# A change to a kernel

A Trainium2 kernel in raw Bass. Each change is traced through the code before it is run; then its result is given, and at the end why.

## The inputs

The reference program's inputs, by name, type and shape:

~~~text
x: float32 [6250, 256]
src: int32 [100000]
dst: int32 [100000]
edge_weight: float32 [100000]
L0_mix_Wqkv: float32 [768, 256]
L0_mix_bqkv: float32 [768]
L0_mix_Wproj: float32 [256, 256]
L0_mix_bproj: float32 [256]
L0_mix_temperature: float32 [1, 8, 1, 1]
L0_ffn_gate_w: float32 [256, 16]
L0_ffn_gate_b: float32 [16]
L0_ffn_w1: float32 [16, 256, 512]
L0_ffn_b1: float32 [16, 512]
L0_ffn_w2: float32 [16, 512, 256]
L0_ffn_b2: float32 [16, 256]
L0_ffn_gamma: float32 [256]
L0_ffn_beta: float32 [256]
~~~

## The kernel

This version passes the check below. Parts that the changes do not touch are left out, as marked.

~~~python
from contextlib import ExitStack
import concourse.bass as bass
from concourse import mybir
ALU = mybir.AluOpType
ACT = mybir.ActivationFunctionType
AX = mybir.AxisListType
F32 = mybir.dt.float32
I32 = mybir.dt.int32
BF16 = mybir.dt.bfloat16
U32 = mybir.dt.uint32
P = 128
N = 6250
E = 100000
C = 256
H, D = 8, 32
X = 16
F = 512
FC = F // P
NT = 50
NP = NT * P
EB = 8
GB = 12
NBK = 49
CT = 16
# ... lines 25 to 27 left out
NB = 104
NRB = NB * EB // 64
assert NRB * 64 == NB * EB
DUMMY = 1024 * P
SPREAD = (N - P) // (P - 1)
assert SPREAD * (P - 1) + P - 1 < N
CW = CT * P + P
WID = NBK * CT
TG = 112
NTG = WID // TG
assert TG * NTG == WID and TG % CT == 0
BEND = [7, 14, 21, 28, 35, 42, 47, 49]
# ... lines 40 to 47 stand in the diff
QB = 4
NQB = (NK + QB - 1) // QB
# ... lines 50 to 64 stand in the diff
U = 5
NU = NT // U
R = NP + P
ZW = C + 4
FT = 113
FTL = FT + 4
assert FT >= (2 * NK * P + X * (P - 1)) // P and FT % 4 == 1
# ... lines 72 to 86 left out
def gap_edges(z):
    first, n = first_edge(z), first_edge(z + 1) - first_edge(z)
    cut = [first + -(-i * n // GAPS) for i in range(GAPS + 1)]
    return [range(cut[i], cut[i + 1]) for i in range(GAPS)]
def finish_edges(i):
    return range(KP + sum(FINS[:i]), KP + sum(FINS[:i + 1]))
def pair_order():
    order = [("edge", e) for e in range(QP)]
    for z in range(2 * NQB):
        for i, gap in enumerate(gap_edges(z)):
            if i < 2 and z and z % 2 == 0:
                order.append(("proj", QB * (z // 2 - 1) + 2 * i))
            order += [("edge", e) for e in gap]
    order.append(("proj", NK - 1))
# ... lines 101 to 122 stand in the diff
            last = 1 - (last if unit is None else unit)
            side[what, i] = last
            need[what, i] = held[last]
        held[side[what, i]] = ADDS[p + 1]
        if what == "edge":
            unit = None if sums(what, i) else side[what, i]
    return side, need
SIDE, OPEN = banks()
def program(nc, x, srcT, dstT, wT, wqkvT, bqkv, wprojT, bproj, temp, gate_w, gate_b, w1, b1T, w2, b2,
            gamma, beta, out):
    with ExitStack() as ctx:
        def sb(name, shape, dt=F32):
            return ctx.enter_context(nc.sbuf_tensor(name, shape, dt))
        def sem(name):
            return ctx.enter_context(nc.semaphore(name))
# ... lines 138 to 144 left out
        rec_dram = nc.dram_tensor("rec_dram", [2 * LW, 1], I32).ap()
# ... lines 146 to 149 left out
        ident = sb("ident", [P, P])
# ... lines 151 to 176 left out
        def part(shape, dt=F32):
            n = 1
            for k in shape[1:]:
                n *= k
            a = big[:, used[0]:used[0] + n]
            used[0] += n
            if dt != F32:
                a = a.bitcast(dt)
            if len(shape) == 3:
                a = a.rearrange("p (a b) -> p a b", a=shape[1])
            if len(shape) == 4:
                a = a.rearrange("p (a b c) -> p a b c", a=shape[1], b=shape[2])
            return a
# ... lines 190 to 202 left out
        dstA = part([P, NB * EB], I32)
        locA = part([P, NB * EB])
        wA = part([P, NB * EB])
        iotaP = part([P, P])
# ... lines 207 to 244 left out
        wd = [wdA[:, k, :] for k in range(2 * EB)]
        gx = [part([P, C]) for k in range(GB)]
# ... lines 247 to 250 left out
        rg = [part([P, P]) for _ in range(NRB)]
# ... lines 252 to 286 left out
        brun = part([P, 8, NBK])
        offs = part([P, 2, 7])
        jsel = part([P, NBK])
# ... lines 290 to 296 stand in the diff
        off = part([P, 1])
        pidx = part([P, 1])
        hi64 = part([P, 1])
# ... lines 300 to 303 left out
        tailw = part([P, 1])
        gbase = part([P, 7])
        p16I = part([P, 1], I32)
# ... lines 307 to 321 stand in the diff
        used[0] = late0
        srcI = part([P, ET], I32)
        dstI = part([P, ET], I32)
        bktI = part([P, ET], I32)
        locI = part([P, ET], I32)
        assert used[0] <= ROW0
# ... lines 328 to 331 left out
        selI = ohs0[:, 1536:2048].rearrange("p (s i) -> p s i", s=16)
        w1s = big[:, 0:X * 1024].rearrange("p (e c f) -> p e c f", e=X, c=2)
        w2s = big[:, X * 1024:2 * X * 1024].rearrange("p (e c f) -> p e c f", e=X, c=FC)
# ... lines 335 to 341 stand in the diff
        xT = [mid[:, 4096 + C * k:4096 + C * (k + 1)].rearrange("p (c n) -> p c n", c=2) for k in range(2)]
        oT = [oT0, [mid[:, 4096 + 512 * k:4608 + 512 * k] for k in range(2)]]
        feat = [[kk[k].rearrange("p h s d -> p (h s d)")[:, 512 * h:512 * (h + 1)] for h in range(4)] for k in range(2)]
        zt5 = [mid[:, o:o + U * ZW].rearrange("p (u c) -> p u c", u=U) for o in (2528, 3828, 0)]
        pad0 = mid[:, 4200:4200 + ZW]
        spread = big[:, ROW0 + 44 * C:ROW0 + 48 * C].bitcast(I32)
# ... lines 348 to 354 stand in the diff
        idf = sb("idf", [P, U, 2])
        ranks = late[:, 512:912].rearrange("p (k n) -> p k n", k=5)
        oh = [ranks[:, k, :].rearrange("p (u e) -> p u e", u=U) for k in range(2)]
# ... lines 358 to 360 left out
        idxz = [sb(f"idxz{k}", [P, U, 2], I32) for k in range(3)]
        padrow = mid[:, 2264:2264 + ZW]
# ... lines 363 to 386 left out
        bank = [ctx.enter_context(nc.psum_tensor(f"bank{k}", [P, 512], F32)) for k in range(4)]
        bqk = ctx.enter_context(nc.psum_tensor("bqk", [P, 1024], F32))
        b67 = ctx.enter_context(nc.psum_tensor("b67", [P, 1024], F32))
        b6, b7 = b67[:, 0:512], b67[:, 512:1024]
        ps_xT = bqk[:, 3 * C:4 * C]
        ps_csum = bank[0][:]
        ps_pair = [b6, b7]
        ps_rank = [bqk[:, 0:WID], b67[:, 0:WID]]
        ps_tt = bank[2][0:TG, 0:NTG]
# ... lines 396 to 402 stand in the diff
        ps_X = bqk[:, 512:1024]
        ps_zT = [b6[:, 0:C], b7[:, 0:C]]
        ps_lg = [bank[0][:, 0:U * X], bank[3][:, 0:U * X]]
# ... lines 406 to 436 left out
        s_idxr = sem("s_idxr")
        s_rg = sems("s_rg", (NRB + 1) // 2)
        s_rect = sem("s_rect")
        s_recs = sem("s_recs")
        s_bkt = sem("s_bkt")
        s_bktT = sem("s_bktT")
        s_bktld = sem("s_bktld")
        s_add = sem("s_add")
        s_off = sem("s_off")
# ... lines 446 to 456 left out
        s_gath = sems("s_gath", GB // 2)
# ... lines 458 to 543 left out
        def _(sp):
# ... lines 545 to 554 left out
            sp.dma_start(rec_dram[LW:LW + DUMMY, :].rearrange("(p r) o -> p (r o)", p=P),
                         zero[:, 0:DUMMY // P].bitcast(I32)).then_inc(s_rz, 16)
# ... lines 557 to 560 left out
            sp.dma_start(rec_dram[0:DUMMY, :].rearrange("(p r) o -> p (r o)", p=P), spread).then_inc(s_rz, 16)
            def store_sorted(c):
                sp.wait_ge(s_foldS, c + 1)
                sp.dma_start(sort_dram[c * 2 * CW:(c + 1) * 2 * CW, :].rearrange("(w r) o -> w (r o)", w=2)[:, 0:CT * P]
                             .rearrange("w (c s) -> w c s", c=CT),
                             permC[c % 2][0:32, :].bitcast(I32)).then_inc(s_sort[c % 2], 16)
# ... lines 567 to 571 left out
            for c in range(NCH):
# ... lines 573 to 582 left out
                if c == 2 * NU + 2:
                    for k in range(2):
                        sp.dma_start(sum_dram[k][NP:NP + P, :], zero[:, 0:C]).then_inc(s_zz, 16)
                    sp.dma_start(z_dram[X * R:, :].rearrange("(r p) c -> p r c", p=P),
                                 pad0.unsqueeze(1).broadcast_to([P, 20, ZW])).then_inc(s_pz, 16)
# ... lines 588 to 595 left out
            sp.wait_ge(s_add, ADDS[PAIRS])
# ... lines 597 to 617 left out
            def load_b2(t, k):
                ex = sp.value_load(expI[0:1, ds(t, 1)], min_val=0, max_val=X - 1)
                sp.dma_start(b2t[k], bass.AP(tensor=b2.tensor, offset=b2.offset + ex * C, ap=[[0, P], [1, C]])).then_inc(s_b2in[k], 16)
# ... lines 621 to 651 left out
        def _(pool):
            n = [0]
            def done(ins):
                n[0] += 1
                ins.then_inc(s_const, 1)
            def masked(t, pattern, op, base, cm, fill, also=None):
                pool.wait_ge(s_const, n[0])
                done(pool.affine_select(out=t, in_=t, pattern=pattern, compare_op=op, fill=fill, base=base,
                                        channel_multiplier=cm))
# ... lines 661 to 663 left out
            done(pool.memset(ident[:], 0.0))
            done(pool.memset(upper[:], 1.0))
            done(pool.memset(ones[:], 1.0))
            done(pool.memset(blk, 1.0))
            done(pool.memset(vmask, 1.0))
            done(pool.iota(iota16[:], [[1, X]], base=0, channel_multiplier=0, allow_small_or_imprecise_dtypes=True))
            done(pool.iota(base16[:], [[R, X]], base=0, channel_multiplier=0, allow_small_or_imprecise_dtypes=True))
            done(pool.iota(iotaP, [[1, P]], base=0, channel_multiplier=0, allow_small_or_imprecise_dtypes=True))
# ... lines 672 to 678 stand in the diff
            done(pool.iota(bselI, [[-(TG // CT), NTG], [1, NBK]], base=0, channel_multiplier=0, allow_small_or_imprecise_dtypes=True))
            masked(ident[:], [[-1, P]], ALU.not_equal, 0, 1, 1.0)
            masked(upper[:], [[1, P]], ALU.is_gt, 0, -1, 0.0)
            masked(triF, [[1, TG]], ALU.is_gt, 0, -1, 0.0)
            assert n[0] == NFIRST
            masked(hi64, [[0, 1]], ALU.is_ge, 63, -1, 1.0)
# ... lines 685 to 702 left out
            pool.iota(tailz[0:64, :].bitcast(I32), [[SPREAD * P, P]], base=0, channel_multiplier=P).then_inc(s_tailm, 1)
            pool.memset(tailz[64:P, :], 0.0).then_inc(s_tailm, 1)
            pool.wait_ge(s_tailm, 2)
            def fetch_batch(m):
                k, end = m % 2, BEND[m]
                first = BEND[m - 1] if m else 0
                pool.wait_ge(s_idxs, m + 1)
                for c in range(first, end):
# ... lines 711 to 713 left out
                    pool.indirect_dma_start(out=win[7 * k + c - first].bitcast(I32), out_offset=None, in_=sort_dram,
                                            in_offset=bass.IndirectOffsetOnAxis(ap=idxg[k][:, c - first:c - first + 1], axis=0)
                                            ).then_inc(s_win[c - first], 16)
            def move(c):
# ... lines 718 to 722 left out
                pool.indirect_dma_start(out=rec_dram, in_=win[7 * (m % 2) + j].bitcast(I32), in_offset=None,
                                        out_offset=bass.IndirectOffsetOnAxis(ap=idxs[m % 2][:, j:j + 1], axis=0)
                                        ).then_inc(s_scat, 16)
            last = len(BEND) - 1
# ... lines 727 to 730 left out
            fetch_batch(last)
            for c in range(BEND[last - 1] - 2, NCH):
                move(c)
            pool.wait_ge(s_idxt, 1)
            pool.wait_ge(s_scat, 16 * NCH)
            pool.indirect_dma_start(out=rec_dram, in_=tailz.bitcast(I32), in_offset=None,
                                    out_offset=bass.IndirectOffsetOnAxis(ap=idxt[:, 0:1], axis=0)
                                    ).then_inc(s_scat, 16)
# ... lines 739 to 756 stand in the diff
                pool.sem_inc(s_here, 1)
                for j in range(unit_tiles(u)):
                    for m in range(2):
                        pool.indirect_dma_start(out=z_dram, in_=zt5[k][:, j, :], in_offset=None,
                                                out_offset=bass.IndirectOffsetOnAxis(ap=idxz[k][:, j, m:m + 1], axis=0)
# ... lines 762 to 764 left out
            pool.iota(thr, [[P, NT]], base=0, channel_multiplier=0, allow_small_or_imprecise_dtypes=True).then_inc(s_dz, 1)
            pool.iota(tau, [[1, FTL]], base=0, channel_multiplier=0, allow_small_or_imprecise_dtypes=True).then_inc(s_dz, 1)
            pool.wait_ge(s_dz, 3)
            pool.iota(padrow[:, C:C + 1], [[0, 1]], base=NP, channel_multiplier=1, allow_small_or_imprecise_dtypes=True).then_inc(s_dz, 1)
# ... lines 769 to 773 left out
            for t in range(FT):
# ... lines 775 to 777 left out
                pool.indirect_dma_start(out=sum_dram[t % 2], in_=yo[t % 4], in_offset=None,
                                        out_offset=bass.IndirectOffsetOnAxis(ap=idxy[t % 4][:, 0:1], axis=0),
                                        compute_op=ALU.add).then_inc(s_ysc[t % 4], 16)
                if 4 <= t < 4 + NK:
                    mine = acc[:, t - 4, :]
                    pool.tensor_tensor(mine, mine, beta_b[:], ALU.add).then_inc(s_xb, 1)
            pool.wait_ge(s_gb, 32)
            for u in range(NU):
                pool.wait_ge(s_fn, u + 1)
                n = unit_tiles(u)
                pool.tensor_tensor(zc[u][:, 0:n, :], zc[u][:, 0:n, :], gamma_b.unsqueeze(1).broadcast_to([P, n, C]), ALU.mult).then_inc(s_gm, 1)
        @block.scalar
        def _(act):
# ... lines 791 to 816 left out
            def sort_totals(c):
# ... lines 818 to 820 left out
                act.activation(ttS[c % 2][0:TG, 0:NTG], ps_tt, ACT.Copy).then_inc(s_ttS, 1)
            def sort_table(c):
# ... lines 823 to 826 left out
                act.activation(ntab[m % 2][:, c - (BEND[m - 1] if m else 0), :], ps_tot, ACT.Copy).then_inc(s_totS, 1)
            def sort_perm(c):
# ... lines 829 to 831 left out
                act.activation(perm4[c % 2], ps_perm, ACT.Copy).then_inc(s_perm4, 1)
            def sort_fold(c):
# ... lines 834 to 836 left out
                act.activation(permC[c % 2][0:32, :], ps_fold, ACT.Copy).then_inc(s_foldS, 1)
            def sort_slots(c):
# ... lines 839 to 845 left out
                mine = ohs[c % 2][:, 0:OHA, :]
                act.activation(mine, mine, ACT.Relu, scale=-1.0, bias=ones[:, 0:1]).then_inc(s_oha, 1)
            sort_totals(0)
            sort_table(0)
            for i, (lo, hi) in enumerate(((0, 512), (512, 3 * C))):
                act.wait_ge(s_csum, i + 1)
                act.activation(wshift[:, lo:hi], ps_csum[:, 0:hi - lo], ACT.Copy, scale=-1.0 / C).then_inc(s_csumS, 1)
            act.activation(bqkv_b, bqkv_b, ACT.Copy, scale=1.0 / C).then_inc(s_csumS, 1)
# ... lines 854 to 869 left out
            def offsets(q):
                if 4 * q < 2 * EP:
                    if 4 * q >= 2 * EB:
# ... lines 873 to 879 stand in the diff
            def key_turn(s):
                k = s % 2
                if s >= SKIP:
# ... lines 883 to 888 left out
                act.activation(sq, bqk[:, 0:2 * C], ACT.Square).then_inc(s_sq, 1)
                if s:
                    act.wait_ge(s_kd, s)
                act.activation(qkvb, bqk[:, C:2 * C], ACT.Copy).then_inc(s_qk, 1)
                act.activation(rows[:, s, :], bqk[:, 0:C], ACT.Copy).then_inc(s_qk, 1)
                if s >= 2:
                    act.wait_ge(s_acc, s - 1)
                act.activation(vb[k], bqk[:, 2 * C:3 * C], ACT.Copy).then_inc(s_vb, 1)
                answer(NORM_ASKS + s, nrm, ss[:, H:2 * H], ACT.Sqrt, scale=SCALE ** -2)
                act.activation(nrmq[:, s, :], ss[:, 0:H], ACT.Sqrt, scale=SCALE ** -2).then_inc(s_nq, 1)
# ... lines 899 to 905 left out
                act.activation(kx[k][:, :, 1 + P:KX].rearrange("p a (h d) -> p a h d", h=4), kh, ACT.Square).then_inc(s_kx, 1)
# ... lines 907 to 909 left out
            for s in range(NK):
                if s == SKIP:
                    offsets(0)
                    offsets(1)
# ... lines 914 to 920 stand in the diff
                        offsets(e // 2 + 2)
            def turn_q(z):
                n = P * width(z // 2)
# ... lines 924 to 927 left out
                act.activation(qT[z % 2][:, 0:n], ps_X[:, 0:n], ACT.Copy)
                act.activation(sqq[z % 2][:, 0:n], ps_X[:, 0:n], ACT.Square).then_inc(s_qTc, 1)
            def query_half(z):
                n = P * width(z // 2)
                mine = [e // 2 + 2 for e in range(first_edge(z), first_edge(z + 1)) if e % 2 == 0]
                def features(g):
                    for h in range(4):
# ... lines 935 to 938 left out
                        act.activation(feat[g % 2][h][:, 0:n], bank[h][:, 0:n], ACT.Square).then_inc(s_feat, 1)
# ... lines 940 to 977 left out
            def gate_turn(u):
                for j in range(unit_tiles(u)):
                    g = (U * (u % 2) + j) % 2
                    act.wait_ge(s_zTp, u * U + j + 1)
                    act.activation(zT[g], ps_zT[g].rearrange("p (c n) -> p c n", c=2), ACT.Copy).then_inc(s_zT, 1)
# ... lines 983 to 994 left out
            def evac_zT(t, k):
                act.wait_ge(f_zT, t + 1)
                act.activation(zT[k % 2], ps_zT[k % 2].rearrange("p (c n) -> p c n", c=2), ACT.Copy).then_inc(f_zTe, 1)
            def weigh(t, k):
                act.wait_ge(f_yo, t + 3)
                act.wait_ge(f_meta, t + 1)
                act.activation(yo[k], yo[k], ACT.Copy, scale=wslot[k][:]).then_inc(f_ys, 1)
            def expert(t, k, more=True):
                ex = act.value_load(expI[0:1, ds(t, 1)], min_val=0, max_val=X - 1)
                act.wait_ge(f_hT, t + 1)
                for c in range(FC):
                    a = act.activation(hT[k % 2][:, c, :], ps_hT[k % 2][:, c * P:(c + 1) * P], ACT.Relu,
                                       bias=b1c[:, ds(ex * FC + c, 1)])
# ... lines 1008 to 1039 left out
        def _(v):
            n = [0]
            base = [0]
            def mark(ins):
                n[0] += 1
                ins.then_inc(s_dve, 1)
                return base[0] + n[0]
            def need(k):
                v.wait_ge(s_dve, k)
            def join():
                v.wait_ge(s_dve, base[0] + n[0])
            def link(ins):
                mark(ins)
                join()
# ... lines 1054 to 1097 left out
            def places(m):
                k = m % 2
                first = BEND[m - 1] if m else 0
                w = BEND[m] - first
                v.wait_ge(s_totS, BEND[m])
                if m:
                    at = mark(v.tensor_copy(brun[:, 0, :], brun[:, BEND[m - 1] - (BEND[m - 2] if m > 1 else 0), :]))
                    need(at)
                N_ = ntab[k][:, 0:w, 0:NBK]
                S_ = ntab[k][:, 0:w, NBK:2 * NBK]
                at = mark(v.tensor_scalar(cupI[:, 0:w, :], N_, 127.0, None, ALU.add))
                run = mark(v.tensor_tensor(brun[:, 1, :], brun[:, 0, :], N_[:, 0, :], ALU.add))
                need(at)
                at = mark(v.tensor_scalar(ncolI[:, 0:w, :], cupI[:, 0:w, :], 7, None, ALU.arith_shift_right))
# ... lines 1112 to 1116 left out
                at = mark(v.tensor_tensor_scan(cend[:, 0:w, :].rearrange("p j b -> p (j b)"),
# ... lines 1118 to 1124 left out
                at = mark(v.tensor_tensor(cbeg[:, 0:w, :], cend[:, 0:w, :], ncolI[:, 0:w, :], ALU.subtract))
# ... lines 1126 to 1132 left out
                at = mark(v.scalar_tensor_tensor(out=vsel[:, 0:w, :], in0=cbeg[:, 0:w, :], scalar=-float(P), in1=brun[:, 0:w, :],
# ... lines 1134 to 1140 left out
                at = mark(v.tensor_tensor(vsel[:, 0:w, :], vsel[:, 0:w, :], msel[:, 0:w, :], ALU.mult))
                need(at)
                mark(v.tensor_reduce(offs[:, 0, 0:w], usel[:, 0:w, :], AX.X, ALU.add))
                at = mark(v.tensor_reduce(offs[:, 1, 0:w], vsel[:, 0:w, :], AX.X, ALU.add))
# ... lines 1145 to 1147 left out
                at = mark(v.scalar_tensor_tensor(out=idxg[k][:, 0:w], in0=offs[:, 0, 0:w], scalar=float(first * 2 * CW),
# ... lines 1149 to 1152 left out
            def sort_chunk(c):
# ... lines 1154 to 1161 left out
                at = mark(v.tensor_scalar(pkI[:, 1, :], rawI, 127, None, ALU.bitwise_and))
# ... lines 1163 to 1169 left out
                at = mark(v.tensor_tensor(hit, iotaC.unsqueeze(1).broadcast_to([P, CT, CT]),
# ... lines 1171 to 1183 left out
            def sort_setup():
# ... lines 1185 to 1207 left out
                mark(v.scalar_tensor_tensor(out=packed, in0=dstI, scalar=float(P), in1=locI, op0=ALU.mult, op1=ALU.add))
                mark(v.tensor_scalar(brun[:, 0, :], iotaP[:, 0:NBK], float(CAP), float(DUMMY), ALU.mult, ALU.add))
                mark(v.tensor_scalar(bbase, iotaP[:, 0:NBK], float(CAP), float(DUMMY), ALU.mult, ALU.add))
                mark(v.tensor_scalar(wordo, hi64, float(LW), None, ALU.mult))
# ... lines 1212 to 1220 stand in the diff
                mark(v.memset(reset[:, :, 0:1], 0.0))
                mark(v.tensor_scalar(colp128, colp, float(P), None, ALU.mult))
# ... lines 1223 to 1233 stand in the diff
                mark(v.tensor_tensor(sel.rearrange("p g f -> p (g f)"), wrapF.rearrange("p s i -> p (s i)"),
                                     selI.rearrange("p s i -> p (s i)"), ALU.add))
                join()
            def sort_finish():
                last = brun[:, BEND[-1] - BEND[-2], :]
# ... lines 1239 to 1276 stand in the diff
                    v.wait_ge(s_rect, g + 1)
                    mark(v.tensor_copy(wA[:, cols], ps_rec[g % 2][:, 64:P]))
                    if g:
                        v.wait_ge(s_recs, g)
                    link(v.tensor_copy(rpk[:], ps_rec[g % 2][:, 0:64]))
                    link(v.tensor_scalar(dstA[:, cols], rpk[:], 7, None, ALU.arith_shift_right))
                    link(v.tensor_scalar(rpk[:], rpk[:], 127, None, ALU.bitwise_and))
                    v.tensor_copy(locA[:, cols], rpk[:]).then_inc(s_recs, 1)
            def qrow(t):
                return flat(rows[:, ds(t, 1), :])
            def weights(q):
                if 4 * q < 2 * EP:
# ... lines 1289 to 1306 stand in the diff
                link(v.tensor_tensor(mine, mine, bprojE.unsqueeze(1).broadcast_to([P, width(b), C]), ALU.add))
            def collect_proj(i):
                p = ORDER["proj", i]
                v.wait_ge(s_pair, p + 1)
                for j in range(min(2, NK - i)):
                    v.wait_ge(s_add, ADDS[p] + j)
                    v.tensor_tensor(tile(i + j), tile(i + j), ps_pair[SIDE["proj", i]][:, C * j:C * (j + 1)], ALU.add).then_inc(s_add, 1)
            def edge(e):
# ... lines 1315 to 1357 left out
            def finish_moments():
# ... lines 1359 to 1372 left out
                for a in range(2):
                    at = ling[a]
# ... lines 1375 to 1399 left out
            def scale_queries(b):
# ... lines 1401 to 1404 left out
                mine = rows[:, QB * b:QB * b + w, :].rearrange("p t (h d) -> p (t h) d", d=D)
                v.tensor_tensor(mine, mine, by.rearrange("p t h -> p (t h)").unsqueeze(2).broadcast_to([P, w * H, D]), ALU.mult).then_inc(s_qr, 1)
# ... lines 1407 to 1455 left out
            def gate_back(u):
# ... lines 1457 to 1470 left out
                v.tensor_tensor(df[:, 0:n], m8[:, 0:n, 1], m8[:, 0:n, 0], ALU.subtract).then_inc(s_df, 1)
# ... lines 1472 to 1534 left out
            v.wait_ge(s_bktld, 1)
# ... lines 1536 to 1545 left out
            v.wait_ge(s_add, ADDS[PAIRS])
# ... lines 1547 to 1625 left out
        def _(pe):
# ... lines 1627 to 1635 left out
            def rank(c):
# ... lines 1637 to 1643 left out
                for g in range(NTG):
                    held = ttS[k][0:TG, g:g + 1].broadcast_to([TG, P])
# ... lines 1646 to 1689 left out
                    rank(c + 1)
                if c:
                    fold(c - 1)
                permute(c)
# ... lines 1694 to 1707 stand in the diff
                    if e % 2 == 0 and j == 0:
# ... lines 1709 to 1719 stand in the diff
                b = i // QB
                pe.wait_ge(s_o, 2 * b + 2)
                if OPEN["proj", i]:
                    pe.wait_ge(s_add, OPEN["proj", i])
                for j in range(min(2, NK - i)):
                    cols = slice(P * (i + j - QB * b), P * (i + j - QB * b + 1))
# ... lines 1726 to 1729 left out
            def moments(s, part_):
# ... lines 1731 to 1735 left out
                if part_ < 2:
                    for j in range(4):
                        h = 4 * part_ + j
                        pe.matmul(bank[part_][D * j:D * (j + 1), :], vb[k][:, D * h:D * (h + 1)],
                                  kk[k][:, h].rearrange("p s i -> p (s i)"), start=(s == 0), stop=(s == NK - 1),
                                  skip_group_check=True)
                else:
                    for c in range(2):
                        pe.matmul(bank[2 + c][:, 0:KX], vb[k][:, P * c:P * (c + 1)], kx[k][:, c, :], start=(s == 0), stop=False,
                                  skip_group_check=True)
# ... lines 1746 to 1782 left out
            pe.wait_ge(s_pos, NCH)
            turn_xn(0)
            project_in(0)
# ... lines 1786 to 1792 stand in the diff
                key_turn(s)
                if s == 0:
                    turn_table()
            pe.wait_ge(s_bktld, 1)
# ... lines 1797 to 1836 left out
            def answer(z, g):
# ... lines 1838 to 1842 left out
                for h in range(4):
                    pe.matmul(ps_Y[D * h:D * (h + 1), 0:n], m2T[c][:, g, D * h:D * (h + 1)], feat[g % 2][h][:, 0:n],
                                  start=(g == 0), stop=(g == 3), skip_group_check=True).then_inc(s_ym, 1)
# ... lines 1846 to 1907 left out
            def rank(u):
                n = unit_tiles(u)
                mine = ps_rk[:, 0:n * X]
# ... lines 1911 to 1914 left out
                for j in range(n - 1):
                    later = n - 1 - j
                    a = pe.matmul(ps_rk[:, (j + 1) * X:n * X].rearrange("p (u e) -> p u e", u=later), ones[:],
                                  cc[:, j:j + 1, :].broadcast_to([P, later, X]), start=False, stop=(j == n - 2),
                                  skip_group_check=True)
# ... lines 1920 to 1994 left out
~~~

## The check

Each version is built for the chip and then run in the instruction-level simulator with its race detector on. The run must end, and the outputs must be finite and agree with the reference within bounds. A version can fail by a data race, a semaphore race, a deadlock, NaN or inf, wrong values, a read of memory that it has not written, or a refusal by the build. The simulator fills memory that was never written with NaN and refuses most reads of bytes that still belong to an earlier tile. The race detector takes semaphore waits and drains, with what follows from them, as order. Queue order serves between TensorE's matmuls and transposes, except in the row-tile case below; on another engine it does not order a compute instruction's write after an earlier compute instruction's read, whatever the distance. It also counts as data races, when nothing orders them, two engines on one PSUM bank and 32-partition quadrant, reads included; two matmuls from different row tiles of one tiling mode into one bank and quadrant; and two Pool instructions in which different Q7 cores both read or both write the same 16 partitions, the cores being counted from each operand's start partition. A wait on an engine's compute instruction covers its earlier compute instructions. Most reads of SBUF or PSUM bytes last written under another tensor's name are refused, padding included.

## Change 1, to the kernel above

~~~diff
--- before.py
+++ after.py
@@ -40,8 +40,9 @@
 OHA = 6
 CAP = (ET + 4) * P
 LW = DUMMY + NBK * CAP
-ROWS = 1 << 16
-assert (DUMMY + NBK * CAP) // P < ROWS and NBK * ROWS + ROWS < 1 << 24 and DUMMY // P >= 2 * (NB * EB // 2) + 128
+ROWS = 1 << 17
+HP = P // 2
+assert (DUMMY + NBK * CAP) // HP < ROWS and NBK * ROWS + ROWS < 1 << 24 and DUMMY // HP >= 2 * NB * EB + 2 * P
 BIG = 16384
 DW = 48
 NK = NBK
@@ -50,15 +51,17 @@
 SKIP = 3
 KE = 4
 KP = (NK - SKIP) * KE
-EP = 416
-assert EP % 2 == 0 and 2 * EP <= NB * EB and 2 * EP * P >= E + NBK * (P - 1)
-TILES = -(-E // P)
-OCTS, QUADS, PAIRED = (-(-(TILES - k * NBK) // (k + 1)) * (k + 1) // 2 for k in (7, 3, 1))
-assert OCTS % 4 == 0 and (QUADS - OCTS) % 2 == 0
+EP = 404
+HALVES = -(-E // HP)
+assert EP % 2 == 0 and 2 * EP <= NB * EB and 4 * EP >= HALVES + NBK - 1
+OCTS, QUADS, PAIRED, SOLO = (-(-(HALVES - k * NBK) // (k + 1)) * (k + 1) // 4 for k in (15, 7, 3, 1))
+assert OCTS % 4 == 0 and (QUADS - OCTS) % 2 == 0 and QUADS % 2 == 0 and PAIRED % 2 == 0 and SOLO % 2 == 0
+HG = 2 * SOLO // 64
+FRG = NRB + NRB - HG
 FINS = (4, 2, 2, 2)
 QP = KP + sum(FINS)
-PERS = (9, 9)
-ENT = 4 * NBK
+PERS = (9, 8)
+ENT = 5 * NBK
 SCALE = float(D) ** 0.25
 EPS_N = 1e-12
 EPS_LN = 1e-5
@@ -101,22 +104,40 @@
     return {what: i for i, what in enumerate(order)}
 ORDER = pair_order()
 PAIRS = len(ORDER)
-def unit_edges(e):
+def listed():
+    order = list(range(QP))
+    units = [[e for e in range(u, u + 4) if e >= QP] for u in range(QP - QP % 4, OCTS, 4)]
+    units += [[e, e + 1] for e in range(OCTS, PAIRED, 2)]
+    rest = [[e, e + 1] for e in range(PAIRED, EP, 2)]
+    for i, unit in enumerate(units):
+        order += unit
+        for more in rest[i * len(rest) // len(units):(i + 1) * len(rest) // len(units)]:
+            order += more
+    assert sorted(order) == list(range(EP))
+    return order
+LISTED = listed()
+def unit_edges(i):
+    e = LISTED[i]
     n = 4 if e < OCTS else 2 if e < QUADS else 1
-    first = e - (e - (0 if e < OCTS else OCTS)) % n
+    first = i - (e - (0 if e < OCTS else OCTS)) % n
     return range(first, first + n)
 def sums(what, i):
     if what == "proj":
         return min(2, NK - i)
     if i != unit_edges(i)[-1]:
         return 0
-    return 1 if i < PAIRED else 2
+    return 1 if LISTED[i] < PAIRED else 2 if LISTED[i] < SOLO else 4
 ADDS = [0]
 for each in ORDER:
     ADDS.append(ADDS[-1] + sums(*each))
 def banks():
     side, need, held, last, unit = {}, {}, [0, 0], 1, None
     for p, (what, i) in enumerate(ORDER):
+        if what == "edge" and LISTED[i] >= SOLO:
+            assert unit is None
+            side[what, i], need[what, i], last = 0, held[:], 1
+            held = [ADDS[p] + 2, ADDS[p + 1]]
+            continue
         if what == "edge" and i != unit_edges(i)[0]:
             side[what, i] = unit
         else:
@@ -290,7 +311,6 @@
         fsel = part([P, NBK])
         bbase = part([P, NBK])
         fcupI = part([P, NBK], I32)
-        fncolI = part([P, ENT], I32)
         fend = part([P, ENT])
         fbeg = part([P, ENT])
         frow = part([P, ENT])
@@ -307,15 +327,15 @@
         p16 = part([P, 1])
         pidxI = part([P, 1], I32)
         pm32 = part([P, 1])
-        colj = part([P, NRB])
-        rowj = part([P, NRB])
-        row13 = part([P, NRB])
-        bk13 = part([P, NRB], I32)
-        pk13 = part([P, NRB], I32)
+        colj = part([P, FRG])
+        rowj = part([P, FRG])
+        row13 = part([P, FRG])
+        bk13 = part([P, FRG], I32)
+        pk13 = part([P, FRG], I32)
         bval = part([P, NBK])
         rpk = sb("rpk", [P, 64], I32)
         assert used[0] <= ROW0, used[0]
-        idxr = sb("idxr", [P, NRB], I32)
+        idxr = sb("idxr", [P, NRB + NRB - HG], I32)
         idxg = [sb(f"idxg{k}", [P, 7], I32) for k in range(2)]
         idxs = [sb(f"idxs{k}", [P, 7], I32) for k in range(2)]
         idxt = sb("idxt", [P, 1], I32)
@@ -335,7 +355,8 @@
         mid = sb("mid", [P, 5128])
         zero = mid[:, 0:U * C]
         ohs[1] = mid[:, 1280:1280 + CT * P].rearrange("p (t s) -> p t s", t=CT)
-        bktM = mid[0:64, 0:NB * EB].rearrange("p (g n) -> p g n", g=NRB)
+        fncolI = mid[:, 3328:3328 + ENT].bitcast(I32)
+        bktM = mid[0:64, 0:64 * FRG].rearrange("p (g n) -> p g n", g=FRG)
         wrapF = mid[:, 3328:3840].rearrange("p (s i) -> p s i", s=16)
         bselI = mid[:, 3840:3840 + NTG * NBK].rearrange("p (g b) -> p g b", g=NTG)
         kk = [kk0, mid[:, 0:4096].rearrange("p (h s d) -> p h s d", h=H, s=16)]
@@ -348,7 +369,7 @@
         late = sb("late", [P, 912])
         zT = [late[:, 2 * P * k:2 * P * (k + 1)].rearrange("p (c n) -> p c n", c=2) for k in range(2)]
         wshift = late[:, 0:3 * C]
-        tileB = late[0:1, 0:NB * EB].bitcast(I32)
+        tileB = late[0:1, 0:2 * EP + 2 * (EP - SOLO)].bitcast(I32)
         lg = sb("lg", [P, U, X])
         m8 = sb("m8", [P, U, 8])
         i8 = sb("i8", [P, U, 8], U32)
@@ -396,7 +417,7 @@
         ps_tot = bank[3][:, 0:2 * NBK]
         ps_perm = bank[0][:, 0:P]
         ps_fold = bank[1][0:32, 0:P]
-        ps_bkt = b67[0:1, 0:NB * EB]
+        ps_bkt = b67[0:1, 0:64 * FRG]
         ps_rec = [(b6, b7)[k][:, 0:P] for k in range(2)]
         ps_bp = bank[1][:, 0:C]
         ps_Y = bqk[:, 0:512]
@@ -672,7 +693,7 @@
             done(pool.iota(iotaBf, [[1, NBK], [0, CT]], base=0, channel_multiplier=0, allow_small_or_imprecise_dtypes=True))
             done(pool.iota(pidx, [[0, 1]], base=0, channel_multiplier=1, allow_small_or_imprecise_dtypes=True))
             done(pool.iota(pidxI, [[0, 1]], base=0, channel_multiplier=1))
-            done(pool.iota(colj, [[64, NRB]], base=0, channel_multiplier=1, allow_small_or_imprecise_dtypes=True))
+            done(pool.iota(colj[:, 0:NRB], [[64, NRB]], base=0, channel_multiplier=1, allow_small_or_imprecise_dtypes=True))
             done(pool.memset(hi64, 0.0))
             done(pool.memset(triF, 1.0))
             done(pool.iota(iotaC, [[1, CT]], base=BIG // P, channel_multiplier=0, allow_small_or_imprecise_dtypes=True))
@@ -739,18 +760,28 @@
             pool.wait_ge(s_idxr, 1)
             pool.wait_ge(s_scat, 16 * (NCH + 1))
             rec_rows = rec_dram.rearrange("(l r) o -> l (r o)", r=P)
-            for g in range(NRB):
+            rec_halves = rec_dram.rearrange("(l r) o -> l (r o)", r=HP)
+            for g in range(HG):
                 pool.indirect_dma_start(out=rg[g].bitcast(I32), out_offset=None, in_=rec_rows,
                                         in_offset=bass.IndirectOffsetOnAxis(ap=idxr[:, g:g + 1], axis=0)
                                         ).then_inc(s_rg[g // 2], 16)
+            for g in range(HG, NRB):
+                for k in range(2):
+                    at = g + k * (NRB - HG)
+                    pool.indirect_dma_start(out=rg[g][:, HP * k:HP * (k + 1)].bitcast(I32), out_offset=None, in_=rec_halves,
+                                            in_offset=bass.IndirectOffsetOnAxis(ap=idxr[:, at:at + 1], axis=0)
+                                            ).then_inc(s_rg[g // 2], 16)
             pool.wait_ge(s_xnst, 16 * NU)
             for t in range(2 * EP):
-                if t % 64 == 0:
+                if t % 64 == 0 and t < 2 * QP:
                     pool.wait_ge(s_recs, t // 64 + 1)
+                if t == 2 * QP:
+                    pool.wait_ge(s_recs, NRB)
+                col = 2 * LISTED[t // 2] + t % 2
                 if t >= GB and t % 2 == 0:
                     pool.wait_ge(s_pair, ORDER["edge", (t - GB) // 2] + 1)
                 pool.indirect_dma_start(out=gx[t % GB], out_offset=None, in_=xn_dram,
-                                        in_offset=bass.IndirectOffsetOnAxis(ap=dstA[:, t:t + 1], axis=0)
+                                        in_offset=bass.IndirectOffsetOnAxis(ap=dstA[:, col:col + 1], axis=0)
                                         ).then_inc(s_gath[t // 2 % (GB // 2)], 16)
             def scatter_z(u, k):
                 pool.wait_ge(s_idxz, u + 1)
@@ -873,7 +904,8 @@
                         act.wait_ge(s_pair, ORDER["edge", 2 * q - EB + 1] + 1)
                     act.wait_ge(s_recs, NRB)
                     for t in range(4 * q, 4 * q + 4):
-                        act.activation(wd[t % (2 * EB)], iotaP, ACT.Square, scale=-1.0, bias=locA[:, t:t + 1]).then_inc(s_off, 1)
+                        col = 2 * LISTED[t // 2] + t % 2
+                        act.activation(wd[t % (2 * EB)], iotaP, ACT.Square, scale=-1.0, bias=locA[:, col:col + 1]).then_inc(s_off, 1)
             def evac_xT(s, k):
                 act.wait_ge(s_xTp, s + 1)
                 act.activation(xT[k], ps_xT.rearrange("p (c n) -> p c n", c=2), ACT.Identity, bias=ones[:, 0:1]).then_inc(s_xT, 1)
@@ -914,7 +946,9 @@
                 key_turn(s)
                 if s == 1:
                     act.wait_ge(s_bktT, 1)
-                    act.activation(tileB, ps_bkt, ACT.Copy).then_inc(s_bktld, 1)
+                    second = 64 * NRB + 2 * SOLO - 64 * HG
+                    act.activation(tileB[:, 0:2 * EP], ps_bkt[:, 0:2 * EP], ACT.Copy)
+                    act.activation(tileB[:, 2 * EP:], ps_bkt[:, second:second + 2 * (EP - SOLO)], ACT.Copy).then_inc(s_bktld, 1)
             for i in range(4):
                 for e in finish_edges(i):
                     if e % 2 == 0:
@@ -1212,9 +1246,9 @@
                 mark(v.scalar_tensor_tensor(out=colp, in0=hi64, scalar=-64.0, in1=pidx, op0=ALU.mult, op1=ALU.add))
                 mark(v.memset(reset, 1.0))
                 mark(v.memset(fbeg, 1.0))
-                mark(v.tensor_scalar(bval, iotaP[:, 0:NBK], float(CAP // P + ROWS), float(DUMMY // P - 128), ALU.mult, ALU.add))
+                mark(v.tensor_scalar(bval, iotaP[:, 0:NBK], float(CAP // HP + ROWS), float(DUMMY // HP - 256), ALU.mult, ALU.add))
                 mark(v.tensor_scalar(gbase, iotaP[:, 0:7], float(2 * CW), None, ALU.mult))
-                mark(v.scalar_tensor_tensor(out=colj, in0=hi64.broadcast_to([P, NRB]), scalar=-64.0, in1=colj, op0=ALU.mult, op1=ALU.add))
+                mark(v.scalar_tensor_tensor(out=colj[:, 0:NRB], in0=hi64.broadcast_to([P, NRB]), scalar=-64.0, in1=colj[:, 0:NRB], op0=ALU.mult, op1=ALU.add))
                 mark(v.tensor_scalar(wrapF, selR, float(D), -float(D), ALU.is_ge, ALU.mult))
                 mark(v.tensor_scalar(selI, selI, pm32, None, ALU.is_equal))
                 join()
@@ -1223,11 +1257,13 @@
                 mark(v.scalar_tensor_tensor(out=colw, in0=colp, scalar=float(P), in1=wordo, op0=ALU.mult, op1=ALU.add))
                 mark(v.scalar_tensor_tensor(out=gbase, in0=hi64.broadcast_to([P, 7]), scalar=float(CW), in1=gbase, op0=ALU.mult, op1=ALU.add))
                 mark(v.tensor_scalar(tailw, colp, float(NBK), float(P), ALU.is_ge, ALU.mult))
-                mark(v.scalar_tensor_tensor(out=rowj, in0=hi64.broadcast_to([P, NRB]), scalar=float(LW // P), in1=colj, op0=ALU.mult, op1=ALU.add))
+                link(v.tensor_scalar(colj[:, 0:NRB], colj[:, 0:NRB], 2.0, None, ALU.mult))
+                link(v.tensor_scalar(colj[:, NRB:FRG], colj[:, HG:NRB], 1.0, None, ALU.add))
+                mark(v.scalar_tensor_tensor(out=rowj, in0=hi64.broadcast_to([P, FRG]), scalar=float(LW // HP), in1=colj, op0=ALU.mult, op1=ALU.add))
                 mark(v.tensor_tensor(wrapF, wrapF, selR, ALU.add))
                 join()
                 mark(v.tensor_tensor(tailw, tailw, colp, ALU.mult))
-                mark(v.tensor_scalar(rowj, rowj, 128.0, None, ALU.add))
+                mark(v.tensor_scalar(rowj, rowj, 256.0, None, ALU.add))
                 mark(v.tensor_scalar(wrapF, wrapF, pm32, None, ALU.is_equal))
                 join()
                 mark(v.tensor_tensor(tailw, tailw, wordo, ALU.add))
@@ -1239,38 +1275,37 @@
                 mark(v.scalar_tensor_tensor(out=jsel, in0=iotaP[:, 0:NBK], scalar=colp, in1=last, op0=ALU.is_equal, op1=ALU.mult, accum_out=off))
                 link(v.tensor_tensor(fsel, last, bbase, ALU.subtract))
                 v.tensor_tensor(idxt[:], off, tailw, ALU.add).then_inc(s_idxt, 1)
-                classes = [slice(NBK * i, NBK * (i + 1)) for i in range(4)]
-                link(v.tensor_scalar(fcupI, fsel, 127.0, None, ALU.add))
-                link(v.tensor_scalar(fcupI, fcupI, 7, None, ALU.arith_shift_right))
-                for i, bits in enumerate((1016, 4, 2, 1)):
+                classes = [slice(NBK * i, NBK * (i + 1)) for i in range(5)]
+                link(v.tensor_scalar(fcupI, fsel, 63.0, None, ALU.add))
+                link(v.tensor_scalar(fcupI, fcupI, 6, None, ALU.arith_shift_right))
+                for i, bits in enumerate((2032, 8, 4, 2, 1)):
                     mark(v.tensor_scalar(fncolI[:, classes[i]], fcupI, bits, None, ALU.bitwise_and))
                 join()
                 link(v.tensor_tensor_scan(fend, fbeg, fncolI, 0.0, ALU.mult, ALU.add))
                 link(v.tensor_tensor(fbeg, fend, fncolI, ALU.subtract))
-                link(v.tensor_tensor(frow.rearrange("p (i b) -> p i b", i=4), bval.unsqueeze(1).broadcast_to([P, 4, NBK]),
-                                     fbeg.rearrange("p (i b) -> p i b", i=4), ALU.subtract))
-                for i in range(1, 4):
-                    mark(v.tensor_tensor(frow[:, classes[i]], frow[:, classes[i]], fncolI[:, classes[0]], ALU.add))
-                join()
-                for i in range(2, 4):
-                    mark(v.tensor_tensor(frow[:, classes[i]], frow[:, classes[i]], fncolI[:, classes[1]], ALU.add))
-                join()
-                link(v.tensor_tensor(frow[:, classes[3]], frow[:, classes[3]], fncolI[:, classes[2]], ALU.add))
+                link(v.tensor_tensor(frow.rearrange("p (i b) -> p i b", i=5), bval.unsqueeze(1).broadcast_to([P, 5, NBK]),
+                                     fbeg.rearrange("p (i b) -> p i b", i=5), ALU.subtract))
+                for j in range(4):
+                    for i in range(j + 1, 5):
+                        mark(v.tensor_tensor(frow[:, classes[i]], frow[:, classes[i]], fncolI[:, classes[j]], ALU.add))
+                    join()
                 mark(v.tensor_tensor(fbeg[:, 0:ENT - 1], frow[:, 0:ENT - 1], frow[:, 1:ENT], ALU.subtract))
                 mark(v.tensor_scalar(fbeg[:, ENT - 1:ENT], frow[:, ENT - 1:ENT], -float(NBK * ROWS), None, ALU.add))
                 v.wait_ge(s_perm, NCH)
                 join()
-                for g in range(NRB):
+                for g in range(FRG):
                     mark(v.scalar_tensor_tensor(out=ohs[g % 2].rearrange("p t s -> p (t s)")[:, ENT * (g // 2):ENT * (g // 2 + 1)],
                                                 in0=fend, scalar=colj[:, g:g + 1], in1=fbeg, op0=ALU.is_gt, op1=ALU.mult,
                                                 accum_out=row13[:, g:g + 1]))
                 join()
                 link(v.tensor_scalar(pk13, row13, float(NBK * ROWS), None, ALU.add))
-                mark(v.tensor_scalar(bk13, pk13, 16, None, ALU.arith_shift_right))
+                mark(v.tensor_scalar(bk13, pk13, 17, None, ALU.arith_shift_right))
                 link(v.tensor_scalar(pk13, pk13, ROWS - 1, None, ALU.bitwise_and))
-                v.tensor_tensor(idxr[:], pk13, rowj, ALU.add).then_inc(s_idxr, 1)
-                v.tensor_tensor(bktM, bk13[0:64, :].unsqueeze(2).broadcast_to([64, NRB, 64]),
-                                ident[0:64, 0:64].unsqueeze(1).broadcast_to([64, NRB, 64]), ALU.mult).then_inc(s_bkt, 1)
+                link(v.tensor_tensor(pk13, pk13, rowj, ALU.add))
+                link(v.tensor_scalar(idxr[:, 0:HG], pk13[:, 0:HG], 1, None, ALU.arith_shift_right))
+                v.tensor_copy(idxr[:, HG:FRG], pk13[:, HG:FRG]).then_inc(s_idxr, 1)
+                v.tensor_tensor(bktM, bk13[0:64, :].unsqueeze(2).broadcast_to([64, FRG, 64]),
+                                ident[0:64, 0:64].unsqueeze(1).broadcast_to([64, FRG, 64]), ALU.mult).then_inc(s_bkt, 1)
             def unpack():
                 for g in range(NRB):
                     cols = slice(64 * g, 64 * (g + 1))
@@ -1289,18 +1324,21 @@
                     mine = wdA[:, 4 * q % (2 * EB):4 * q % (2 * EB) + 4, :]
                     v.wait_ge(s_off, 4 * (q + 1))
                     v.scalar_tensor_tensor(out=mine, in0=mine, scalar=0.0,
-                                           in1=wA[:, 4 * q:4 * q + 4].unsqueeze(2).broadcast_to([P, 4, P]),
+                                           in1=wA[:, 2 * LISTED[2 * q]:2 * LISTED[2 * q] + 4].unsqueeze(2).broadcast_to([P, 4, P]),
                                            op0=ALU.is_equal, op1=ALU.mult).then_inc(s_d, 1)
-            def collect_edge(e):
-                p = ORDER["edge", e]
-                for j in range(sums("edge", e)):
-                    bk = v.value_load(tileB[0:1, 2 * e + j:2 * e + j + 1], min_val=0, max_val=NT - 1)
+            def collect_edge(i):
+                p, e = ORDER["edge", i], LISTED[i]
+                for j in range(sums("edge", i)):
+                    side, half, at = SIDE["edge", i], j, 2 * e + j
+                    if e >= SOLO:
+                        side, half, at = j // 2, j % 2, (2 * e + j // 2 if j % 2 == 0 else 2 * EP + 2 * (e - SOLO) + j // 2)
+                    bk = v.value_load(tileB[0:1, at:at + 1], min_val=0, max_val=NT - 1)
                     mine = flat(acc[:, ds(bk, 1), :])
                     if j == 0:
                         v.wait_ge(s_pair, p + 1)
                     if ADDS[p] + j:
                         v.wait_ge(s_add, ADDS[p] + j)
-                    v.tensor_tensor(mine, mine, ps_pair[SIDE["edge", e]][:, C * j:C * (j + 1)], ALU.add).then_inc(s_add, 1)
+                    v.tensor_tensor(mine, mine, ps_pair[side][:, C * half:C * (half + 1)], ALU.add).then_inc(s_add, 1)
             def add_bias(b):
                 v.wait_ge(s_add, ADDS[ORDER["edge", first_edge(2 * b + 1) - 1] + 1])
                 mine = acc[:, QB * b:QB * b + width(b), :]
@@ -1694,14 +1732,15 @@
             fold(NCH - 1)
             def turn_records():
                 for g in range(NRB):
-                    pe.wait_ge(s_rg[g // 2], 16 * min(2, NRB - g // 2 * 2))
+                    pe.wait_ge(s_rg[g // 2], 16 * sum(1 if i < HG else 2 for i in range(g // 2 * 2, min(g // 2 * 2 + 2, NRB))))
                     if g >= 2:
                         pe.wait_ge(s_recs, g - 1)
                     pe.transpose(ps_rec[g % 2], rg[g], ident[:]).then_inc(s_rect, 1)
             def edge(e):
                 unit = unit_edges(e)
                 to = ps_pair[SIDE["edge", e]]
-                if e == unit[0] and OPEN["edge", e]:
+                whole = LISTED[e] < SOLO
+                if whole and e == unit[0] and OPEN["edge", e]:
                     pe.wait_ge(s_add, OPEN["edge", e])
                 for j in range(2):
                     t = 2 * e + j
@@ -1709,11 +1748,21 @@
                         pe.wait_ge(s_d, e // 2 + 1)
                     if j == 0:
                         pe.wait_ge(s_gath[e % (GB // 2)], 32 * (e // (GB // 2) + 1))
-                    if e < PAIRED:
+                    if not whole:
+                        if OPEN["edge", e][j]:
+                            pe.wait_ge(s_add, OPEN["edge", e][j])
+                        a = pe.matmul(ps_pair[j][:, 0:C], wd[t % (2 * EB)][0:HP, :], gx[t % GB][0:HP, :], start=True, stop=True,
+                                      skip_group_check=True)
+                    elif LISTED[e] < PAIRED:
                         a = pe.matmul(to[:, 0:C], wd[t % (2 * EB)], gx[t % GB], start=(e == unit[0] and j == 0),
                                       stop=(e == unit[-1] and j == 1), skip_group_check=True)
                     else:
                         a = pe.matmul(to[:, C * j:C * (j + 1)], wd[t % (2 * EB)], gx[t % GB], start=True, stop=True, skip_group_check=True)
+                if not whole:
+                    for j in range(2):
+                        t = 2 * e + j
+                        a = pe.matmul(ps_pair[j][:, C:2 * C], wd[t % (2 * EB)][HP:P, :], gx[t % GB][HP:P, :], start=True, stop=True,
+                                      skip_group_check=True)
                 a.then_inc(s_pair, 1)
             def proj(i):
                 to = ps_pair[SIDE["proj", i]]
@@ -1786,7 +1835,7 @@
             def turn_table():
                 pe.wait_ge(s_bkt, 1)
                 flat_ = bktM.rearrange("p g n -> p (g n)")
-                for lo, hi in ((0, 512), (512, NB * EB)):
+                for lo, hi in ((0, 512), (512, 64 * FRG)):
                     a = pe.matmul(ps_bkt[:, lo:hi], ones[0:64, 0:1], flat_[:, lo:hi], start=True, stop=True)
                 a.then_inc(s_bktT, 1)
             for s in range(SKIP):
~~~

### Trace

**Step 1. The hunks, in order.**
- Constants: `ROWS` goes to 1<<17 and `HP = 64` is new.
- `EP = 404`; `SOLO`, `HG`, `FRG` are new; `PERS` and `ENT = 5*NBK` change.
- `LISTED` permutes the edges. `unit_edges`, `sums` and `banks` read through it.
- `fncolI` leaves `big` for `mid[:, 3328:3573]`. `colj`, `rowj`, `row13`, `bk13`, `pk13` get FRG columns, and so does `idxr`.
- `bktM`, `ps_bkt` and `tileB` widen.
- Pool: the iota is narrowed, groups HG..NRB-1 are fetched as half rows, and the `xn` gather uses `col`.
- ACT: `offsets` uses `col`, and `tileB` is copied in two parts.
- DVE: set-up of `colj`/`rowj`, `sort_finish` with five classes, `weights`, `collect_edge`.
- PE: `turn_records` counts, `edge` with 64-row matmuls into `ps_pair`, `turn_table` width.

**Step 2. Constants.** HALVES = ceil(100000/64) = 1563. 4·404 = 1616 against 1563+48 = 1611: holds. OCTS: 828 → 52·16 = 832, //4 = 208. QUADS: 1220 → 1224, 306. PAIRED: 1416, 354. SOLO: 1514, //4 = 378. The parity asserts hold (98 is even). HG = 756//64 = 11, FRG = 15. NBK·ROWS+ROWS = 6,553,600, below 2^24. DUMMY//HP = 2048 against 1664+256 = 1920. `first_edge` is left out, so its use of `PERS` is not checked.

**Step 3. LISTED and units.** QP = 194. The first units are [194,195], [196..199], then pairs from 208; inserted rests are pairs from 354. Does a unit split? For i=194, `first = 194 - 194%4 = 192`, range 192..195, and positions 192, 193 are the identity, so the unit is contiguous. `weights` takes four columns from `2*LISTED[2*q]`; every even position starts a consecutive pair, so the slice is right. A rest never falls inside a unit, so `assert unit is None` can fire only if some unit were open, and rests follow complete units.

**Step 4. Row lookup.** Entry rows carry bucket·2^17 + row. The row field is at least 2048−256−1611 = 181, so no borrow. `fend > colj` sums the telescoping differences; a position past all gives 0, so bucket 49 and row 256+col ≤ 1919, inside the dummy region. Whole tiles (t < 704, half 2t < 1408) lie in even classes (at least 1514 halves), so the shift by 1 in `idxr[:, 0:HG]` loses nothing. `colj[:, NRB:FRG]` is written from `colj[:, HG:NRB]` (2 columns each) under `link` before `rowj` reads it. The scratch at `ENT * (g // 2)` ends at 1715+245 = 1960 ≤ 2048.

**Step 5. fncolI over wrapF.** `wrapF` occupies mid 3328:3840; its last printed read, into `sel`, is followed by `join()`. `fncolI` is written later by the same engine after that join. `ohs[1]` ends at 3328. No collision shows here; lines 358-386 of other views are unseen.

**Step 6. Record fetch counts.** g=10 adds 16 and g=11 adds 32 to `s_rg[5]`; PE waits 16·3 = 48. g=12 adds 32 to `s_rg[6]`; the wait is 32. Each wait takes the full total, so partial arrivals cannot satisfy it. `at` is 11,13 then 12,14, matching the first and second halves.

**Step 7. Gather loop.** At t=384 the wait is `s_recs` ≥ 7 with col = t. At t=388 it is `s_recs` ≥ 13, after which any column ≤ 807 is valid. `s_gath` and `s_pair` still count by list position.

**Step 8. The bucket table.** `second` = 832+756−704 = 884, 52 columns, ending at 936 ≤ 960. `tileB` is 808+52 = 860 of 912. The unsignalled first ACT copy is covered by the second's `s_bktld`. PE writes 512+448 columns, one bank each, and waits `s_bktld` before the banks are used for records.

**Step 9. banks and collect for solo edges.** `need` holds both sides. `held = [ADDS[p]+2, ADDS[p+1]]` matches collect, where j=0,1 read side 0 and j=2,3 side 1. For j=1 the table index is 2·EP+2(e−SOLO), the second half of tile 2e, whose product goes to `ps_pair[0][:, C:2*C]`. The values agree. DVE reads only after `s_pair`, which sits on the last matmul.

**Step 10. The solo matmuls on PE.** Is the order among the four enough? Take the first solo edge, LISTED = 378. Instructions:
1. `ps_pair[0][:, 0:C]` from `wd[...][0:HP, :]`: partitions 0-63, bank b6.
2. `ps_pair[1][:, 0:C]` from the same rows: bank b7.
3. `ps_pair[0][:, C:2 * C]` from `wd[...][HP:P, :]`: partitions 64-127, bank b6.
4. `ps_pair[1][:, C:2 * C]`, rows 64-127, bank b7.

The output spans all 128 partitions, so every quadrant is shared. `b6` is 512 fp32, 2 KiB, one bank: columns 0:256 and 256:512 are in the same bank. Per the Trainium skill's tensor engine page, the row position comes from where the operands start in SBUF, so 1 and 3 are row tiles 0 and 64 of the same 64-row mode. The skill's PSUM page says different row tiles must not access one bank at the same time and that software must order them; it measured error 1004 from two such writes.

**Step 11. Is there a wait between 1 and 3?** The waits lie at j=0 and j=1 (`s_d`, `s_gath`, `OPEN`), all before 2. `OPEN["edge", e][1]` concerns adds of earlier occupants of b7, not completion of matmul 1. The second loop, `if not whole: for j in range(2)`, has no wait at all, and only the final `a.then_inc(s_pair, 1)` signals. Matmul 2 between them is also row tile 0 and signals nothing. Queue order does not serve across row tiles, so 1 and 3 are unordered, as are 2 and 4. This occurs on each of the 26 solo edges (378..403), so no schedule avoids it. Disjoint columns do not help, since the conflict goes by bank and quadrant.

**Step 12. Remaining places.** Consecutive solo edges: the next edge's row-tile-0 write to b6 waits on `s_add` of collections that follow `s_pair`, so it is ordered. A whole edge following uses K=128, another mode, and waits `OPEN` likewise. Operands starting at partition 64 are a legal row position.

**Step 13. Forecast.** The index arithmetic, counts and table layout hold where printed. The finding is certain: unordered writes from row tiles 0 and 64 into one PSUM bank and quadrant within each solo edge. Nothing earlier was found to deadlock, misread or be refused. The forecast is a data race report on `ps_pair`.

Verdict before the run: it fails with a data race (chance of passing: 8 in 100).

### Result

The version failed with a data race.

~~~text
PsumBankConflict: PSUM bank conflict (core 0): PE WRITE(b67) and the earlier PE WRITE(b67) both use PSUM bank 6, partitions 0-31, and nothing orders them: the earlier instruction is PE instruction #4321 and engine PE is only synchronized with PE instructions through #4320. PSUM collision: two Tensor Engine matmuls from different row tiles (stationary operands at SBUF partitions 0 and 64, tiling mode 64x128) write the same PSUM bank quadrant (partitions 0-127 and 0-127) without ordering. The PE array runs different row tiles of one tiling mode concurrently; on trn2 this is NRT error 1004 (PSUM_COLLISION) at 4 or more fp32 columns per matmul and silently wrong sums at 1-2 columns.
Prior Instruction I-26879 :  PE Matmult wait:S[s_add]>=161 out=[dt.float32@b67_set:[[1024, 128], [1, 256]]] in=[dt.float32@big_set+16783:[[32768, 64], [1, 256]], dt.float32@big_set+15247:[[32768, 64], [1, 128]]] start_tensor_calc=True stop_tensor_calc=True tile_size=(64, 128) tile_position=(0, 0) 
Current Instruction I-26882 :  PE Matmult out=[dt.float32@b67_set+256:[[1024, 128], [1, 256]]] in=[dt.float32@big_set+2113935:[[32768, 64], [1, 256]], dt.float32@big_set+2112399:[[32768, 64], [1, 128]]] start_tensor_calc=True stop_tensor_calc=True tile_size=(64, 128) tile_position=(64, 0) 
~~~

## Trying a fix

Step 10 of the trace already names this pair: I-26879 at tile_position (0, 0) and I-26882 at (64, 0) both write b67's bank 6, and only the former waits, on `s_add` >= 161. The repair gives each row tile its own bank; `collect_edge` must follow that mapping.

~~~diff
--- before.py
+++ after.py
@@ -1332,5 +1332,5 @@
                     side, half, at = SIDE["edge", i], j, 2 * e + j
                     if e >= SOLO:
-                        side, half, at = j // 2, j % 2, (2 * e + j // 2 if j % 2 == 0 else 2 * EP + 2 * (e - SOLO) + j // 2)
+                        side, half, at = j // 2, j % 2, (2 * e + j if j < 2 else 2 * EP + 2 * (e - SOLO) + j - 2)
                     bk = v.value_load(tileB[0:1, at:at + 1], min_val=0, max_val=NT - 1)
                     mine = flat(acc[:, ds(bk, 1), :])
@@ -1750,7 +1750,7 @@
                         pe.wait_ge(s_gath[e % (GB // 2)], 32 * (e // (GB // 2) + 1))
                     if not whole:
-                        if OPEN["edge", e][j]:
-                            pe.wait_ge(s_add, OPEN["edge", e][j])
-                        a = pe.matmul(ps_pair[j][:, 0:C], wd[t % (2 * EB)][0:HP, :], gx[t % GB][0:HP, :], start=True, stop=True,
+                        if j == 0 and OPEN["edge", e][0]:
+                            pe.wait_ge(s_add, OPEN["edge", e][0])
+                        a = pe.matmul(ps_pair[0][:, C * j:C * (j + 1)], wd[t % (2 * EB)][0:HP, :], gx[t % GB][0:HP, :], start=True, stop=True,
                                       skip_group_check=True)
                     elif LISTED[e] < PAIRED:
@@ -1760,7 +1760,9 @@
                         a = pe.matmul(to[:, C * j:C * (j + 1)], wd[t % (2 * EB)], gx[t % GB], start=True, stop=True, skip_group_check=True)
                 if not whole:
+                    if OPEN["edge", e][1]:
+                        pe.wait_ge(s_add, OPEN["edge", e][1])
                     for j in range(2):
                         t = 2 * e + j
-                        a = pe.matmul(ps_pair[j][:, C:2 * C], wd[t % (2 * EB)][HP:P, :], gx[t % GB][HP:P, :], start=True, stop=True,
+                        a = pe.matmul(ps_pair[1][:, C * j:C * (j + 1)], wd[t % (2 * EB)][HP:P, :], gx[t % GB][HP:P, :], start=True, stop=True,
                                       skip_group_check=True)
                 a.then_inc(s_pair, 1)
~~~

Rows 0-63 now write only `ps_pair[0]` and rows 64-127 only `ps_pair[1]`, so no bank receives both row tiles within an edge. Between edges the `OPEN` waits order each bank after its collection, and `held` still matches two adds per side. The collect indices become 2e, 2e+1 and then the two second halves, so the sums stay the same. No semaphore or space is added. What remains is a fault that the first message hid, in left-out users of `mid` or later stages. Chance of passing: 85 in 100.

The patched version passed the check.

The run confirms that the printed check accepts the layout; the version was not run on a chip. The patch cures the fault: in each edge at or above `SOLO`, `b6` now receives row tile 0 alone and `b7` row tile 64 alone. It keeps the 64-row matmuls and the half-row fetch whole. A completion increment on the second matmul, with a PE wait for it between the two loops of `edge`, would also order the pairs (not run).

## Why change 1 failed

The deciding rule stands on the Trainium skill's PSUM page and in the message: TensorE queue order does not order different row tiles of one tiling mode in one bank and quadrant, and disjoint columns do not help. Before the change every printed edge matmul took operands over all 128 partitions, so no second row tile existed and queue order was enough.

A chip may raise the error too: that page measured error 1004 at 4 or more columns, and these matmuls have 256, though matmul two stands between the named pair (not run).

The trace in hindsight. The forecast was right. Steps 10 and 11 decided it. Recounted and agreeing: 1563, 1611, 208, 306, 354, 378, FRG 15, 181, 1919, 1960, the 48 and 32 counts, 936, 860 and 26 solo edges. One side remark is false, in step 5: "lines 358-386 of other views are unseen"; `idxz` and `padrow` among them are printed, and `padrow` is `mid[:, 2264:2264 + ZW]`, ending at 2524, clear of `fncolI`. Step 2 left `first_edge` to unprinted lines, and step 5 did not weigh `kk[1]` (`mid[:, 0:4096]`) and `zt5[0]` (from 2528 to 3828), printed views that overlap `fncolI`; the patched version, which shares them, passed. The failing run bears out step 11's pair one and three; it does not name two and four. The patched version's pass shows no checker objection to the lookup and counts, which it shares.

To carry over. When matmuls are split into half-row operands, list for each PSUM bank and quadrant which row tiles of one tiling mode write it, and require either a single row tile there or a wait or an explicit drain that puts the later write after the earlier one's completion, since disjoint columns and TensorE queue order do not separate row tiles.
